# A change to a kernel

A Trainium2 kernel in raw Bass. Each change is traced through the code before it is run; then its result is given, and at the end why.

## The inputs

From the reference program:

~~~python
kernel_name = 'mk_flamingo_gated_d2_seqx_r8_eb0f34'
~~~

The reference program's inputs, by name, type and shape:

~~~text
x: float32 [64, 64, 256]
ctx_1024: float32 [64, 64, 128]
fside_BxSx2_0: float32 [64, 64, 2]
mask_BxS2_bf1: bool [64, 64]
g_xattn: float32 [2]
g_ffn: float32 [2]
L0_xattn_Wq: float32 [256, 256]
L0_xattn_Wkv: float32 [128, 512]
L0_xattn_Wout: float32 [256, 256]
L0_xattn_bout: float32 [256]
L0_ffn_router_weight: float32 [8, 256]
L0_ffn_gate_up_proj: float32 [8, 352, 256]
L0_ffn_down_proj: float32 [8, 256, 176]
L0_ffn_sh_gate_w: float32 [704, 256]
L0_ffn_sh_up_w: float32 [704, 256]
L0_ffn_sh_down_w: float32 [256, 704]
L0_ffn_shared_gate_w: float32 [1, 256]
L1_xattn_Wq: float32 [256, 2048]
L1_xattn_Wk: float32 [128, 1024]
L1_xattn_Wv: float32 [128, 1024]
L1_xattn_Wo: float32 [2048, 256]
L1_ffn_Wg1: float32 [8, 256]
L1_ffn_Wg2: float32 [8, 8]
L1_ffn_Wup: float32 [8, 128, 256]
L1_ffn_bup: float32 [8, 128]
L1_ffn_Wdown: float32 [8, 256, 128]
L1_ffn_bdown: float32 [8, 256]
~~~

## The kernel

This version passes the check below. Parts that the changes do not touch are left out, as marked.

~~~python
import concourse.bass as bass
from concourse import mybir
from contextlib import ExitStack
import numpy as np
F32 = mybir.dt.float32
FR = mybir.dt.float32r
I32 = mybir.dt.int32
U32 = mybir.dt.uint32
U8 = mybir.dt.uint8
ALU = mybir.AluOpType
ACT = mybir.ActivationFunctionType
AX_X = mybir.AxisListType.X
P = 128
ds = bass.ds
B, S, D = 64, 64, 256
CD = 128
T = B * S
NT = T // P
KT = D // P
H0, HD0 = 32, 8
HG = 4
H1, G1 = 16, 8
E = 8
# ... lines 24 to 31 left out
LOW = 32
KC = LOW + E + 1
START = 4
NA = 16
NF = 8
# ... lines 37 to 43 stand in the diff
REPEAT = 32
CLEAR = ROWS * D // NA // P // REPEAT
NX, NY = 4, 3
HALF = I_MOE // 2
# ... lines 48 to 53 left out
    body(0, first=True)
# ... lines 55 to 66 left out
    def loop(self, i, per, first=0):
# ... lines 68 to 71 left out
    def done(self, ins):
        ins.then_inc(self.sem, 1)
        self.n += 1
        return self.value()
# ... lines 76 to 79 left out
    def wait(self, value=None):
        self.eng.wait_ge(self.sem, self.value() if value is None else value)
def build(nc, a, out):
    with ExitStack() as ctx:
# ... lines 84 to 87 left out
        class Region:
            def __init__(self, at):
                self.at = self.last = at
            def take(self, name, *shape, dtype=F32, over=False):
                n = int(np.prod(shape))
                at = self.last if over else self.at
                t = nc.alloc_sbuf_tensor_at(name, [P, n], dtype, offset=FIRST + 4 * at)
                self.last, self.at = at, max(self.at, at + -(-n // 8) * 8)
                assert self.at <= WORDS, (name, self.at, WORDS)
                v = t[:, :]
                if len(shape) == 1:
                    return v
                names = "abcdef"[:len(shape)]
                return v.rearrange(f"p ({' '.join(names)}) -> p {' '.join(names)}",
                                   **{k: m for k, m in zip(names, shape)})
# ... lines 103 to 125 left out
        maskraw = keep.take("maskraw", S // 4)
# ... lines 127 to 144 left out
        ctxT_b = w1.take("ctxT_b", 4, S)
        mrow_raw = w1.take("mrow_raw", 4 * S)
        mrow = w1.take("mrow", 4 * S, dtype=FR)
        ones_raw = w1.take("ones_raw", P)
        ones = w1.take("ones", P, dtype=FR)
        maskrow = w1.take("maskrow", S)
# ... lines 151 to 155 left out
        cosT = r.take("cosT", NT, S)
        sinT = r.take("sinT", NT, S)
# ... lines 158 to 163 left out
        qs_a, qw_a, ks_a, kw_a = (r.take(n, HG, 2, S) for n in ("qs_a", "qw_a", "ks_a", "kw_a"))
        xn_a = qs_a.rearrange("p g t k -> p (g t k)").rearrange("p (t d) -> p t d", t=2)
        q_rot = r.take("q_rot", HG, 2, S)
        k_rot = r.take("k_rot", HG, 2, S)
        v_bd = r.take("v_bd", 2, 2, 2, 8, LOW)
        NK = 8
        k_hd = [r.take(f"k_hd{n}", HG, S) for n in range(NK)]
        NP = 4
        probs_a = [r.take(f"probs_a{n}", E, S) for n in range(NP)]
# ... lines 173 to 179 stand in the diff
        def ffn_region(n, chunks):
            r = Region(local)
            f = {}
            f["sel"] = r.take(f"sel{n}", chunks, P, dtype=FR)
            f["xn"] = r.take(f"xn{n}", FT, D)
            f["xh"], f["xl"] = zip(*(r.halves(f"xT{n}{m}", KT, FT * P) for m in range(2)))
            f["s"] = [r.take(f"s{n}{m}", FT * P) for m in range(2)]
            f["act"] = [r.take(f"act{n}{m}", FT * P) for m in range(3)]
            f["hh"] = [r.take(f"hh{n}{m}", FT * P, dtype=FR) for m in range(3)]
# ... lines 189 to 197 left out
        f1, _ = ffn_region(1, NC1)
# ... lines 199 to 214 left out
        halves0.append(r.halves("f0_xT1", KT, FT * P))
        f0["xh"], f0["xl"] = zip(*halves0)
        f0["s"] = [r.take(f"f0_s{n}", FT * P) for n in range(3)]
        f0["hh"] = [r.take(f"f0_hh{n}", FT * P, dtype=FR) for n in range(3)]
# ... lines 219 to 234 left out
        xgh, xgl = zip(*(r.halves(f"xg_T{n}", KT, P) for n in range(2)))
        hgh, hgl = zip(*(r.halves(f"hg_T{n}", 2, P) for n in range(2)))
# ... lines 237 to 249 left out
        qT = r.take("qT", 4, H1, S)
        cx_hi, cx_lo, cx_raw = r.split("cx", 4, CD)
        probs_b = [r.take(f"probs_b{n}", G1, S) for n in range(4)]
# ... lines 253 to 260 left out
        bank = [ctx.enter_context(nc.psum_tensor(f"bank{n}", [P, 512], F32)) for n in range(8)]
        tab = {k: nc.dram_tensor(f"{k}_table", (16, NT * S), F32).ap() for k in ("cos", "sin")}
        biases = nc.dram_tensor("mask_biases", (1, B * S), F32).ap()
        xs_dram = nc.dram_tensor("sorted_x", (ROWS, D), F32).ap()
        ys_dram = nc.dram_tensor("sorted_y", (NJ * P, D), F32).ap()
# ... lines 266 to 272 stand in the diff
        b_xn_ready b_xnT_psum b_xh_ready b_xl_ready b_ctx_loaded b_cx_loaded b_q_psum b_q_ready b_cxh b_cxl b_scores b_centred
        b_exp b_recip b_probs b_pT_psum b_pTh b_pTl b_o_psum b_oTh b_oTl b_y_psum b_resid b_mrow
        vector_steps scalar_steps out_stored passed
        g_xn_ready g_xT_psum g_xh_ready g_xl_ready g_logit_psum g_logit_copied g_back_psum g_delta_ready g_exp_ready
# ... lines 277 to 281 left out
        for ph in ("f1",):
# ... lines 283 to 286 left out
        started = dict(
            tensor="""a_xnT_psum a_q_psum a_k_psum a_v_psum a_scores a_pT_psum a_o_psum a_y_psum
                b_xnT_psum b_q_psum b_scores b_pT_psum b_o_psum b_y_psum
                f_xnT_psum f_logit_psum f_logitT_psum f_combT_psum f_gu_psum f_cb_psum f_down_done""",
# ... lines 291 to 298 stand in the diff
            for n in started[name].split():
                for ph in ("f1",) if n.startswith("f_") else (None,):
                    eng.sem_inc(s[n if ph is None else ph + n[1:]], START)
        def angles(table, i):
            return table[:, ds(i * 2, 2), :].rearrange("p t k -> p (t k)").unsqueeze(1).broadcast_to([P, HG, 2 * S])
        block = ctx.enter_context(nc.Block())
        @block.sync
        def _(sp):
# ... lines 307 to 324 left out
            for par in range(2):
                for hh in range(2):
                    sp.dma_start(wv0[:, par, 64 * hh:64 * hh + 64].rearrange("p (q m) -> p q m", q=4),
                                 a["wv0"].rearrange("p (r q h m) -> p r h q m", r=2, q=4, h=2)[:, par, hh]).then_inc(s["w0x_loaded"], 16)
            for j in range(4):
                for hh in range(2):
                    row = LOW * (2 * hh + j % 2)
                    sp.dma_start(wo0[LOW * j + 16 * hh:LOW * j + 16 * hh + 16, :, :],
# ... lines 333 to 335 left out
            for k, dst in (("cos", cosT), ("sin", sinT)):
                for b in range(2):
                    sp.dma_start(dst[64 * b:64 * b + 64, :, :].rearrange("p t c -> p (t c)"),
                                 tab[k][8 * b:8 * b + 8, :].unsqueeze(0).broadcast_to([8, 8, NT * S])).then_inc(
                        s["tables_loaded"], 16)
            sp.wait_ge(s["zeros_ready"], 2)
            with sp.Fori(0, NA) as i:
# ... lines 343 to 347 left out
                sp.dma_start(xs_dram.rearrange("r d -> (r d)")[ds(i * (ROWS * D // NA), ROWS * D // NA)].rearrange(
                    "(p r c) -> p r c", p=P, c=CLEAR), zeros.unsqueeze(1).broadcast_to([P, REPEAT, CLEAR])).then_inc(s["rows_cleared"], 16)
# ... lines 350 to 410 left out
            sp.dma_start(f1["rw_raw"].rearrange("p k m -> p (k m)"), a["rw1"]).then_inc(s["sel1_loaded"], 16)
            sp.dma_start(f1["wg2"][0:E, :], a["wg2"]).then_inc(s["sel1_loaded"], 16)
            sp.wait_ge(s["bd_cleared"], 1)
            sp.dma_start(f1["bd_raw"][0:KC, :], a["bdown"]).then_inc(s["sel1_loaded"], 16)
# ... lines 415 to 422 left out
        def _(pe):
            start(pe, "tensor")
            def split3(dst, lhs, rhs, start, stop):
                (lh, ll), (rh, rl) = lhs, rhs
                pe.matmul(dst, lh, rh, start=start, stop=False, skip_group_check=True)
                pe.matmul(dst, ll, rh, start=False, stop=False, skip_group_check=True)
# ... lines 429 to 435 stand in the diff
                pe.wait_ge(s["a_k_read"], START + i + 1)
                trb = bank[7][:, :].rearrange("p (k t c) -> p k t c", k=KT, t=2)
                for t in range(2):
                    for k in range(KT):
                        m = pe.transpose(trb[:, k, t, :], xn_a[:, t, k * P:(k + 1) * P], ident)
                m.then_inc(s["a_xnT_psum"], 1)
            def queries(i, half):
                pe.wait_ge(s["a_xnT_ready"], START + i + 1)
                qb = bank[7][:, :].rearrange("p (g t k) -> p g t k", g=HG, t=2)
                for g in (2 * half, 2 * half + 1):
                    for k in range(KT):
                        for b in range(2):
                            m = pe.matmul(qb[64 * b:64 * b + 64, g], wq0[:, k, 64 * g:64 * g + 64],
                                          xnT_a[:, k, :, 64 * b:64 * b + 64], start=(k == 0), stop=(k == KT - 1), skip_group_check=True)
                if half == 1:
                    m.then_inc(s["a_q_psum"], 1)
            def keys(i):
                pe.wait_ge(s["a_ctx_loaded"], i * 16 + 16)
                pe.wait_ge(s["a_q_read"], START + i)
# ... lines 455 to 460 left out
            def values(i):
                pe.wait_ge(s["a_v_ready"], START + i * 8)
                vb = bank[6][:, :].rearrange("p (b n) -> p b n", b=4)
                for b in range(4):
                    for par in range(2):
                        m = pe.matmul(vb[64 * par:64 * par + 64, b], ctxT_a[:, b // 2, 64 * (b % 2):64 * (b % 2) + 64],
                                      wv0[:, par, :], start=True, stop=True)
                m.then_inc(s["a_v_psum"], 1)
            def scores0(i, p):
                pe.wait_ge(s["a_khd_ready"], START + i * NS + 2 * p + 2)
                if p % 2 == 0:
                    pe.wait_ge(s["a_q_ready"], START + i * 2 + p // 2 + 1)
                pe.wait_ge(s["a_centred"], START + i * NS + 2 * p)
                for gg in range(2):
                    for hh in range(2):
                        for b in range(2):
                            rows = slice(64 * b + LOW * hh, 64 * b + LOW * hh + LOW)
                            m = pe.matmul(bank[hh][64 * b:64 * b + 64, gg * 256:gg * 256 + 256], q_rot[rows, 2 * (p % 2) + gg, p // 2, :],
                                          k_hd[2 * p + gg][rows].rearrange("p h k -> p (h k)"), start=True, stop=True, skip_group_check=True)
# ... lines 480 to 486 stand in the diff
                                     probs_a[n % NP].rearrange("p h k -> p (h k)")[:, j * P:(j + 1) * P], ident)
                m.then_inc(s["a_pT_psum"], 1)
            def outputs0(i, n):
                p, hh = n // 2, n % 2
                pe.wait_ge(s["a_pT_ready"], START + i * NS + n + 1)
                if n % 4 == 0:
                    pe.wait_ge(s["a_v_ready"], START + i * 8 + 4 + n)
                if hh == 0:
                    pe.wait_ge(s["a_oT_ready"], START + i * 4 + p)
                for b in range(2):
                    for j in range(4):
# ... lines 498 to 503 stand in the diff
                    return
                p = n // 2
                pe.wait_ge(s["a_oT_ready"], START + i * 4 + p + 1)
                if p % 2 == 0:
                    pe.wait_ge(s["a_resid"], START + i * 2 + p // 2)
                m = pe.matmul(bank[5][:, 0:D], oT_a[:, p, :], wo0[:, p % 2, :], start=(p % 2 == 0), stop=(p % 2 == 1))
                if p % 2 == 1:
                    m.then_inc(s["a_y_psum"], 1)
            def late(i, t, lag, step, first):
                if t >= lag:
                    step(i, t - lag)
                elif not first:
                    step(i - 1, t - lag + NS)
            def attend0(i, first=False, last=False):
# ... lines 518 to 524 stand in the diff
                        if t == 0:
                            keys(i + 1)
                        if t == 1:
                            turn_x(i + 1)
# ... lines 529 to 541 left out
            pe.wait_ge(s["a_resid"], START + NA * 2)
            pe.sem_inc(s["a_loop_done"], 1)
            def ffn(ph, f, chunks, hidden, gate, up, down, rows_last):
# ... lines 545 to 589 left out
                def spread(i, u, c):
# ... lines 591 to 596 left out
                    pe.matmul(bank[4][0:M, :], f["sel"][:, c, 0:M], f["cT"][u],
                              start=True, stop=True, skip_group_check=True).then_inc(s[f"{ph}_cb_psum"], 1)
                def down_part(i, u, c):
# ... lines 600 to 604 left out
                    for t in range(FT):
                        y = bank[5 + 2 * (t // 2)][:, (t % 2) * D:(t % 2 + 1) * D]
                        if c == 0 and not gated:
                            cols = f["cT"][u][:, t * P:(t + 1) * P]
                            pe.matmul(y, cols, f["bd_hi"], start=(t % 2 == 0), stop=False, skip_group_check=True)
                            pe.matmul(y, cols, f["bd_lo"], start=False, stop=False, skip_group_check=True)
                        m = split3(y, (f["hh"][c % 3][0:M, t * P:(t + 1) * P], f["hl"][c % 3][0:M, t * P:(t + 1) * P]),
# ... lines 612 to 643 left out
            def turn_g(i, k):
# ... lines 645 to 647 left out
                elif i:
# ... lines 649 to 685 left out
            def down_g(i, c):
# ... lines 687 to 691 left out
                for t in range(FT):
                    m = split3(bank[5 + 2 * (t // 2)][:, (t % 2) * D:(t % 2 + 1) * D],
                               (f0["hh"][n % 3][0:M, t * P:(t + 1) * P], f0["hl"][n % 3][0:M, t * P:(t + 1) * P]),
# ... lines 695 to 704 left out
            for i in range(NF):
                for t in range(NS0 + 3):
# ... lines 707 to 719 left out
                    elif t == 1:
# ... lines 721 to 820 left out
            def scores1(i, b):
# ... lines 822 to 826 left out
                pe.matmul(bank[b % 2][:, :].rearrange("p (g k) -> p g k", g=G1), ones,
                          mrow[:, b * S:(b + 1) * S].unsqueeze(1).broadcast_to([P, G1, S]),
                          start=True, stop=False, skip_group_check=True)
                for g in range(G1):
                    m = pe.matmul(bank[b % 2][:, g * S:(g + 1) * S], qT[:, b, 2 * g:2 * g + 2, :].rearrange("p h q -> p (h q)"),
                                  ctxT_b[:, b, :], start=False, stop=(g == G1 - 1), skip_group_check=True)
                m.then_inc(s["b_scores"], 1)
            def turn_probs1(i, b, last):
                pe.wait_ge(s["b_probs"], START + i * NB + b + 1)
# ... lines 836 to 844 left out
            def outputs1(i, b):
# ... lines 846 to 852 left out
                for n, (c, p) in enumerate(((cx_hi, pTh), (cx_lo, pTh), (cx_hi, pTl))):
                    for par in range(2):
                        rows = slice(64 * par, 64 * par + 64)
                        m = pe.matmul(bank[4 + par][:, :], c[rows, b, :], p[rows, :], start=(n == 0), stop=(n == 2), skip_group_check=True)
                        if n == 2:
                            m.then_inc(s["b_o_psum"], 1)
            def project1(i, t, half):
# ... lines 860 to 863 left out
                for h in range(8 * half, 8 * half + 8):
                    j, par, u = h // 4, (h // 2) % 2, h % 2
                    m = split3(bank[3][:, 0:D], (oTh[:, t, j, par, u, :], oTl[:, t, j, par, u, :]),
# ... lines 867 to 869 left out
            def attend1(i, first=False, last=False):
                def rest(step, *args):
                    if not first:
                        step(i - 1, *args)
                def ahead(step, *args):
                    if not last:
                        step(i + 1, *args)
# ... lines 877 to 915 left out
            ffn("f1", f1, NC1, HID1, None, (hi[0], lo[0]), (hi[1], lo[1]), None)
        @block.scalar
        def _(act):
# ... lines 919 to 923 left out
                act.activation(trig[:, 256 * n:256 * n + 256], ang[:, 256 * n:256 * n + 256], ACT.Sin).then_inc(s["trig_ready"], 1)
            def root(n):
                act.wait_ge(s["sd_wanted"], n + 1)
                act.activation(sd, sd, ACT.Sqrt).then_inc(s["sd_ready"], 1)
# ... lines 928 to 934 stand in the diff
                for t in range(2):
                    tile = ds(i * 2 + t, 1)
                    m = act.activation(xn_a[:, t, :], x[:, tile, :].rearrange("p a d -> p (a d)"), ACT.Identity,
                                       scale=rstd[:, tile], bias=nmr[:, tile])
                m.then_inc(s["a_xn_ready"], 1)
            def xT_copy(i):
                act.wait_ge(s["a_xnT_psum"], START + i + 1)
                act.wait_ge(s["a_q_psum"], START + i)
                act.activation(xnT_a.rearrange("p k t c -> p (k t c)"), bank[7][:, :], ACT.Copy).then_inc(s["a_xnT_ready"], 1)
            def v_copy(i, t, first=False):
                if t == 0:
                    act.wait_ge(s["a_v_psum"], START + i + 1)
                if not first:
                    act.wait_ge(s["a_o_psum"], START + i * NS - 4 + 4 * t)
                vb = bank[6][:, :].rearrange("p (t b h q d) -> p t h b q d", t=2, b=2, h=2, q=8)
                for par in range(2):
                    rows = slice(64 * par, 64 * par + 64)
                    for hh in range(2):
                        at = 16 * hh + 8 * par
                        act.activation(v_bd[rows, t, hh, :, :, at:at + HD0], vb[rows, t, hh], ACT.Copy).then_inc(s["a_v_ready"], 1)
            def pT_copy(i, n):
                act.wait_ge(s["a_pT_psum"], START + i * NS + n + 1)
# ... lines 957 to 980 stand in the diff
                        v_copy(i, 1, first)
                    if not last:
                        if t == 0:
                            norm0(i + 1)
                        if t == 1:
                            xT_copy(i + 1)
                    if t == 5:
                        act.wait_ge(s["w0f_loaded"], i * 16 + 32)
                        act.activation(w0_hi[:, ds(i * WS, WS)], w0_raw[:, ds(i * WS, WS)], ACT.Copy).then_inc(s["w0_hi"], 1)
            act.wait_ge(s["stats_ready"], 1)
# ... lines 991 to 993 left out
            def ffn(ph, f, chunks, hidden, gated):
                last = {c: (hidden - c * P if (c + 1) * P > hidden else P) for c in range(chunks)}
                NL = E + 1 if gated else E
                def xT_high(i, u, k):
                    act.wait_ge(s[f"{ph}_xnT_psum"], START + i * KT + k + 1)
                    act.activation(f["xh"][u][:, k, :], bank[6][:, :], ACT.Copy).then_inc(s[f"{ph}_xh_ready"], 1)
                def logits_copy(i, u):
                    act.wait_ge(s[f"{ph}_logit_psum"], START + i + 1)
                    act.activation(f["lT"][0:NL, :], bank[6][0:NL, :], ACT.Copy if gated else ACT.Tanh).then_inc(
# ... lines 1003 to 1006 left out
                def weights_high(i, u):
                    act.wait_ge(s[f"{ph}_combT_psum"], START + i + 1)
                    act.activation(f["cT"][u][0:NL, :], bank[6][0:NL, :], ACT.Copy).then_inc(s[f"{ph}_cTh_ready"], 1)
# ... lines 1010 to 1015 left out
                def high(i, c):
# ... lines 1017 to 1019 left out
                    act.activation(f["hh"][c % 3][0:M, :], f["act"][c % 3][0:M, :], ACT.Copy).then_inc(
# ... lines 1021 to 1046 left out
            def xh_g(i, k):
# ... lines 1048 to 1050 left out
                act.activation(f0["xh"][i % 2][:, k, :], bank[6][:, :], ACT.Copy).then_inc(s["g_xh_ready"], 1)
            def logits_g(i):
                act.wait_ge(s["g_logit_psum"], i + 1)
                act.activation(f0["lT"][0:E + 1, :], bank[6][0:E + 1, :], ACT.Copy).then_inc(s["g_logit_copied"], 1)
# ... lines 1055 to 1063 left out
            def high_g(i, c):
# ... lines 1065 to 1068 left out
                act.activation(f0["hh"][n % 3][0:M, :], f0["s"][n % 3][0:M, :], ACT.Copy).then_inc(s["g_hh_ready"], 1)
            def down_high(h):
                if h == 0:
                    act.wait_ge(s["dn_loaded"], 16 * DOWN_PIECES)
                act.activation(dn_hi[h], dn_raw[h], ACT.Copy).then_inc(s["dn_hi"], 1)
# ... lines 1074 to 1095 left out
            def xh_x0(j):
# ... lines 1097 to 1099 left out
                act.activation(xgh[j % 2].rearrange("p k t -> p (k t)"), bank[j % 2][:, 0:D], ACT.Copy).then_inc(s["x_xh_ready"], 1)
# ... lines 1101 to 1105 left out
            def hh_x0(j):
# ... lines 1107 to 1109 left out
                act.activation(hgh[j % 2][0:HALF].rearrange("p h t -> p (h t)"), bank[4 + j % 2][0:HALF, 0:2 * P], ACT.Copy).then_inc(
                    s["x_hh_ready"], 1)
            def y_x0(j):
# ... lines 1113 to 1115 left out
                act.activation(ys[j % NY], bank[6 + j % 2][:, 0:D], ACT.Copy).then_inc(s["x_y_ready"], 1)
# ... lines 1117 to 1126 left out
            for c in range(H1 // 2):
                act.wait_ge(s["m_psum"], c + 1)
                act.activation(m_hi[:, 2 * c:2 * c + 2].rearrange("p u k c -> p (u k c)"), bank[c % 4][:, :], ACT.Copy).then_inc(
                    s["scalar_steps"], 1)
            for c in range(H1 // 2):
                act.wait_ge(s["n_psum"], c + 1)
                act.activation(n_hi[:, 2 * c:2 * c + 2, :].rearrange("p u n -> p (u n)"), bank[4 + c % 4][:, :],
                               ACT.Copy).then_inc(s["scalar_steps"], 1)
            NB = 4
            SCALE1 = float(CD) ** -0.5
            def xT_high1(i):
                act.wait_ge(s["b_xnT_psum"], START + i + 1)
                act.wait_ge(s["b_q_psum"], START + i * 8)
                act.activation(xh_b.rearrange("p k t -> p (k t)"), bank[2][:, :], ACT.Copy).then_inc(s["b_xh_ready"], 1)
            def q_copy(i, c):
                act.wait_ge(s["b_q_psum"], START + i * 8 + c + 1)
                act.wait_ge(s["b_scores"], START + i * NB)
                act.activation(qT[:, :, 2 * c:2 * c + 2, :].rearrange("p b h q -> p h b q"),
                               bank[6 + c % 2][:, :].rearrange("p (h b q) -> p h b q", h=2, b=4), ACT.Copy).then_inc(
                    s["b_q_ready"], 1)
            def pth(i, b):
                act.wait_ge(s["b_pT_psum"], START + i * NB + b + 1)
                act.wait_ge(s["b_o_psum"], START + i * NB * 2 + 2 * b)
                act.activation(pTh, bank[2][:, :], ACT.Copy).then_inc(s["b_pTh"], 1)
            def oth(i, b):
                if b % 2 == 0:
                    act.wait_ge(s["b_y_psum"], START + i * 2 + b // 2 - 1)
                for par in range(2):
                    act.wait_ge(s["b_o_psum"], START + i * NB * 2 + 2 * b + par + 1)
                    act.activation(oTh[:, b // 2, :, par, :, (b % 2) * S:(b % 2 + 1) * S],
                                   bank[4 + par][:, :].rearrange("p (j u q) -> p j u q", j=4, u=2), ACT.Copy).then_inc(
                        s["b_oTh"], 1)
            def attend1(i, first=False, last=False):
# ... lines 1160 to 1172 left out
                act.activation(cx_hi, cx_raw, ACT.Copy).then_inc(s["b_cxh"], 1)
# ... lines 1174 to 1193 left out
            oth(NA - 1, 3)
            root(1)
            ffn("f1", f1, NC1, HID1, False)
        @block.gpsimd
# ... lines 1198 to 1203 stand in the diff
            WS = W0N // NA
            AHEAD = 6
            def heads(i, m, first=False):
                p = m // 2
                if m == 0:
                    pool.wait_ge(s["a_k_ready"], START + i + 1)
                if not first:
                    pool.wait_ge(s["a_scores"], START + i * NS + 2 * p + 2 - NS)
                pool.tensor_tensor(k_hd[m], k_rot[:, 2 * (p % 2) + m % 2, p // 2, :].unsqueeze(1).broadcast_to([P, HG, S]),
                                   headmask[:, 0:HG].unsqueeze(2).broadcast_to([P, HG, S]), ALU.mult).then_inc(s["a_khd_ready"], 1)
            def bias(i):
                pool.wait_ge(s["a_xn_ready"], START + i + 1)
                pool.tensor_tensor(x[:, ds(i * 2, 2), :], x[:, ds(i * 2, 2), :],
                                   gbout.unsqueeze(1).broadcast_to([P, 2, D]), ALU.add).then_inc(s["a_bias"], 1)
# ... lines 1218 to 1222 left out
            def keys_in(i):
                sine(i, kw_a, "a_k_swapped", "a_k_turned")
                pool.wait_ge(s["a_khd_ready"], START + i * NS)
                pool.wait_ge(s["a_k_turned"], START + i + 1)
                pool.wait_ge(s["a_k_read"], START + i + 1)
                pool.tensor_tensor(k_rot, ks_a, kw_a, ALU.add).then_inc(s["a_k_ready"], 1)
            def queries_in(i, t, first=False):
                if t == 0:
                    sine(i, qw_a, "a_q_swapped", "a_q_turned")
                    pool.wait_ge(s["a_q_turned"], START + i + 1)
                    pool.wait_ge(s["a_q_read"], START + i + 1)
                if not first:
                    pool.wait_ge(s["a_scores"], START + i * NS - 4 + 4 * t)
# ... lines 1236 to 1244 stand in the diff
                        heads(i + 1, n + AHEAD - NS)
                    if n == 1 and not last:
                        keys_in(i + 1)
                    if n == 2 and not last:
# ... lines 1249 to 1300 left out
            for i in range(NA):
                for b in range(NB):
                    pool.wait_ge(s["b_recip"], START + i * NB + b + 1)
                    pool.tensor_tensor(probs_b[b], probs_b[b], rs_b[:, b, :].unsqueeze(2).broadcast_to([P, G1, S]),
                                       ALU.mult).then_inc(s["b_probs"], 1)
# ... lines 1306 to 1308 left out
            pool.memset(f1["bd_raw"], 0.0).then_inc(s["bd_cleared"], 1)
            pool.memset(f1["sel"].bitcast(F32), 0.0).then_inc(s["sel_cleared"], 1)
            pool.wait_ge(s["sel_cleared"], 1)
            pool.dma_start(f1["sel"][0:KC].rearrange("p c m -> p (c m)"), a["sel1"]).then_inc(s["sel1_cast"], 16)
        @block.vector
        def _(ve):
# ... lines 1315 to 1319 left out
            for n in range(2):
                w = slice(256 * n, 256 * n + 256)
                st.done(ve.tensor_scalar(ang[:, w], pos, tiny[:, n:n + 1], tiny[:, 2 + n:3 + n], ALU.mult, ALU.add))
                st.wait()
                st.done(ve.tensor_scalar(turn[:, w], ang[:, w], 1.0 / TWO_PI, ROUND, ALU.mult, ALU.add))
# ... lines 1325 to 1327 left out
                st.done(ve.tensor_tensor(ang[:, w], ang[:, w], turn[:, w], ALU.add))
                st.wait()
                ve.tensor_scalar(ang[:, w], ang[:, w], PI, -PI, ALU.min, ALU.max).then_inc(s["trig_wanted"], 1)
            ve.tensor_tensor(headmask[:, 0:HG], headmask[:, 0:HG], headmask[:, HG:E], ALU.add).then_inc(s["gbout_ready"], 1)
# ... lines 1332 to 1351 left out
            def stats(n):
                ve.tensor_scalar(sd, mv[:, :, 1], LN_EPS, None, ALU.add).then_inc(s["sd_wanted"], 1)
                ve.wait_ge(s["sd_ready"], n + 1)
                st.done(ve.reciprocal(rstd, sd))
# ... lines 1356 to 1358 left out
            def normalise(dst, tile):
                return ve.tensor_scalar(dst, x[:, ds(tile, 1), :], rstd[:, ds(tile, 1)], nmr[:, ds(tile, 1)], ALU.mult, ALU.add)
            def rsqrt(r, shift, at, count):
# ... lines 1362 to 1365 left out
                st.done(ve.tensor_scalar(v, var, LN_EPS, None, ALU.add))
# ... lines 1367 to 1369 left out
                st.done(ve.tensor_scalar(guess.bitcast(I32), guess.bitcast(I32), -1.0, float(0x5F3759DF), ALU.mult, ALU.add))
                st.wait()
                for step in range(3):
# ... lines 1373 to 1376 left out
                    st.done(ve.tensor_scalar(part, part, -0.5, 1.5, ALU.mult, ALU.add))
                    st.wait()
                    st.done(ve.tensor_tensor(r if step == 2 else guess, guess, part, ALU.mult))
# ... lines 1380 to 1391 left out
            ve.sem_inc(s["stats_ready"], 1)
            NS = 8
# ... lines 1394 to 1400 left out
            def queries(i):
                rope(i, "a_q_psum", qs_a, qw_a, "a_q_read", "a_q_swapped")
            def keys(i):
                ve.wait_ge(s["a_k_ready"], START + i)
                rope(i, "a_k_psum", ks_a, kw_a, "a_k_read", "a_k_swapped")
            def largest0(i, n):
# ... lines 1407 to 1423 stand in the diff
                xt = x[:, ds(i * 2 + u, 1), :].rearrange("p a d -> p (a d)")
                ve.scalar_tensor_tensor(out=xt, in0=bank[5][:, 0:D], scalar=gates[:, 0:1], in1=xt,
                                        op0=ALU.mult, op1=ALU.add).then_inc(s["a_resid"], 1)
            def attend0(i, first=False, last=False):
                for p in range(NS // 2):
# ... lines 1429 to 1443 stand in the diff
                        if not last:
                            keys(i + 1)
                    if p == 1 and not last:
                        queries(i + 1)
                    if p == 2 and not first:
                        resid0(i - 1, 1)
# ... lines 1450 to 1457 stand in the diff
            queries(0)
            attend0(0, first=True)
            with ve.Fori(1, NA - 1) as i:
                st.loop(i, STEPS["a"], 1)
# ... lines 1462 to 1466 left out
            def split_router(f, n, loads, bias):
                ve.wait_ge(s[f"sel{n}_loaded"], loads)
                parts = [tuple(f[f"rw_{k}"] for k in ("hi", "lo", "raw"))]
                if bias:
                    parts.append(tuple(f[f"bd_{k}"] for k in ("hi", "lo", "raw")))
# ... lines 1472 to 1481 left out
            def ffn(ph, f, chunks, hidden, gated, gate, out_stats):
# ... lines 1483 to 1513 left out
                def weights(i, u):
                    ve.wait_ge(s[f"{ph}_exp_ready"], START + i + 1)
                    st.done(ve.tensor_scalar(f["wt"], f["ed"], 0.5, 0.5, ALU.mult, ALU.add))
                    st.done(ve.tensor_scalar(f["w2"], f["ed"][:, :, 0:1], -0.5, 0.5, ALU.mult, ALU.add))
# ... lines 1518 to 1526 left out
                    st.done(ve.tensor_tensor(f["comb"][:, :, 0:E], f["comb"][:, :, 0:E], f["c2"], ALU.add))
                    st.wait()
                    ve.sem_inc(s[f"{ph}_comb_ready"], 1)
                def weights_low(i, u):
                    ve.wait_ge(s[f"{ph}_cTh_ready"], START + i + 1)
                    ve.tensor_tensor(f["cT"][u][LOW:LOW + NL, :], bank[6][0:NL, :], f["cT"][u][0:NL, :],
# ... lines 1533 to 1555 left out
                def low(i, c):
                    M = last[c]
                    ve.wait_ge(s[f"{ph}_hh_ready"], START + i * chunks + c + 1)
                    ve.tensor_tensor(f["hl"][c % 3][0:M, :], f["act"][c % 3][0:M, :], f["hh"][c % 3][0:M, :],
                                     ALU.subtract).then_inc(s[f"{ph}_hl_ready"], 1)
                def block_(i, u, more):
# ... lines 1562 to 1583 left out
                    for y in range(2):
                        xt = x[:, ds(i * FT + 2 * y, 2), :].rearrange("p a d -> p (a d)")
                        st.done(ve.scalar_tensor_tensor(out=xt, in0=bank[5 + 2 * y][:, :], scalar=gates[:, gate:gate + 1], in1=xt,
                                                        op0=ALU.mult, op1=ALU.add))
# ... lines 1588 to 1597 left out
                with ve.Fori(0, NF // 2 - 1) as j:
                    st.loop(j, STEPS[ph])
# ... lines 1600 to 1615 left out
            st.done(ve.tensor_tensor_scan(below, every, ident, 0.0, ALU.mult, ALU.add))
# ... lines 1617 to 1652 left out
            def counts_g(i):
# ... lines 1654 to 1659 left out
                for c in range(TOP):
                    st.done(ve.tensor_tensor(own[:, c], iota8.unsqueeze(1).broadcast_to([P, FT, E]),
                                             f0["ixf"][:, :, c:c + 1].broadcast_to([P, FT, E]), ALU.is_equal))
                st.wait()
                st.done(ve.tensor_tensor(f0["cnt"], own[:, 0], own[:, 1], ALU.add))
                st.wait()
                for t in range(FT):
                    st.done(ve.tensor_tensor(f0["acc"][:, t + 1, :], f0["acc"][:, t, :], f0["cnt"][:, t, :], ALU.add))
                    st.wait()
                ve.sem_inc(s["g_counted"], 1)
            def weights_g(i):
                ve.wait_ge(s["g_exp_ready"], i + 1)
                for c in range(TOP):
                    st.done(ve.tensor_scalar(wts[:, c, tiles_of(i)], f0["ed"][:, :, 0], f0["hg"][:, c:c + 1], f0["hg"][:, 0:1],
                                             ALU.mult, ALU.add))
                st.done(ve.tensor_scalar(f0["sg"][:, tiles_of(i)], f0["ed"][:, :, 1], f0["hg"][:, 0:1], f0["hg"][:, 0:1],
                                         ALU.mult, ALU.add))
            def slots_g(i):
                ve.wait_ge(s["g_place_psum"], i + 1)
                st.done(ve.tensor_tensor(f0["pos"], bank[4][:, 0:FT * E].rearrange("p (t e) -> p t e", t=FT),
                                         capacity.unsqueeze(1).broadcast_to([P, FT, E]), ALU.add))
                st.wait()
                for c in range(TOP):
                    st.done(ve.tensor_tensor(f0["at"][:, c], f0["own"][:, c, tiles_of(i), :], f0["pos"], ALU.mult))
# ... lines 1684 to 1713 left out
                st.done(ve.tensor_reduce(f0["first"], past, AX_X, ALU.add))
# ... lines 1715 to 1737 left out
            def low_g(i, c):
                n, M = i * NS0 + c, width[c]
                ve.wait_ge(s["g_hh_ready"], n + 1)
                ve.tensor_tensor(f0["hl"][n % 3][0:M, :], f0["s"][n % 3][0:M, :], f0["hh"][n % 3][0:M, :], ALU.subtract).then_inc(
# ... lines 1742 to 1872 left out
            def resid1(i, t):
                ve.wait_ge(s["b_y_psum"], START + i * 2 + t + 1)
                xt = x[:, ds(i * 2 + t, 1), :].rearrange("p a d -> p (a d)")
                ve.scalar_tensor_tensor(out=xt, in0=bank[3][:, 0:D], scalar=gates[:, 2:3], in1=xt,
                                        op0=ALU.mult, op1=ALU.add).then_inc(s["b_resid"], 1)
# ... lines 1878 to 1888 left out
            def otl(i, b):
                for par in range(2):
                    ve.wait_ge(s["b_oTh"], START + i * NB * 2 + 2 * b + par + 1)
                    cols = slice((b % 2) * S, (b % 2 + 1) * S)
                    ve.tensor_tensor(oTl[:, b // 2, :, par, :, cols],
                                     bank[4 + par][:, :].rearrange("p (j u q) -> p j u q", j=4, u=2),
                                     oTh[:, b // 2, :, par, :, cols], ALU.subtract).then_inc(s["b_oTl"], 1)
# ... lines 1896 to 2046 left out
~~~

## The check

Each version is built for the chip and then run in the instruction-level simulator with its race detector on. The run must end, and the outputs must be finite and agree with the reference within bounds. A version can fail by a data race, a semaphore race, a deadlock, NaN or inf, wrong values, a read of memory that it has not written, or a refusal by the build. The simulator fills memory that was never written with NaN and refuses most reads of bytes that still belong to an earlier tile.

## Change 1, to the kernel above

~~~diff
--- before.py
+++ after.py
@@ -37,7 +37,7 @@
 FT = NT // NF
 SLOTS = {"f0": dict(norm=0, t0=1, t1=2, logits=3, back=4, largest=4, weigh=5, place=7),
          "f1": dict(norm=0, t0=1, t1=3, logits=4, back=5, largest=5, weigh=6, weights=8)}
-STEPS = {"a": 16, "b": 41, "f1": 58}
+STEPS = {"a": 12, "b": 41, "f1": 58}
 TOP = 2
 NJ = TOP * NT + E - 1
 ROWS = E * T + E * P
@@ -173,7 +173,8 @@
         pT_a = [r.take(f"pT_a{n}", 4, P) for n in range(2)]
         oT_a = r.take("oT_a", HG, P)
         rm_a = r.take("rm_a", 2, E)
-        rs_a = r.take("rs_a", 4, E)
+        inv_a = r.take("inv_a", P)
+        total_a = r.take("total_a", 2, LOW)
         zeros = r.take("zeros", CLEAR)
         pos, ang, turn, trig = (probs_a[n].rearrange("p a b -> p (a b)") for n in range(4))
         pos = pos[:, 0:256]
@@ -266,7 +267,7 @@
         names = """x0_loaded x1_loaded x2_loaded x3_loaded const_loaded w0x_loaded w0f_loaded tables_stored tables_loaded
         gates_ready sd_wanted sd_ready zeros_ready gbout_ready trig_wanted trig_ready
         a_xn_ready a_xnT_psum a_xnT_ready a_ctx_loaded a_q_psum a_k_psum a_v_psum a_q_read a_k_read w0_hi a_bias
-        a_v_ready a_k_ready stats_ready a_q_swapped a_k_swapped a_q_turned a_k_turned a_q_ready a_khd_ready a_scores a_centred a_exp a_recip a_probs a_pT_psum a_pT_ready
+        a_v_ready a_k_ready stats_ready a_q_swapped a_k_swapped a_q_turned a_k_turned a_q_ready a_khd_ready a_scores a_centred a_exp a_pT_psum a_pT_ready
         a_o_psum a_oT_ready a_y_psum a_resid a_loop_done
         sel0_loaded sel1_loaded sel1_cast sel_cleared bd_cleared w1_loaded o1_loaded m_psum m_copied n_psum n_copied w0_split w1_split rw_split
         mask_ready biases_stored valid_psum
@@ -291,8 +292,8 @@
             scalar="""a_q_ready a_oT_ready a_xnT_ready a_v_ready a_exp a_pT_ready w0_hi
                 b_xh_ready b_cxh b_q_ready b_exp b_pTh b_oTh
                 f_xh_ready f_logit_copied f_exp_ready f_silu f_cTh_ready f_hh_ready""",
-            gpsimd="a_q_turned a_k_turned a_khd_ready a_probs a_bias b_probs",
-            vector="""a_xn_ready a_k_ready a_q_swapped a_k_swapped a_q_read a_k_read a_centred a_recip a_resid
+            gpsimd="a_q_turned a_k_turned a_khd_ready a_bias b_probs",
+            vector="""a_xn_ready a_k_ready a_q_swapped a_k_swapped a_q_read a_k_read a_centred a_resid
                 b_xn_ready b_xl_ready b_cxl b_mrow b_centred b_recip b_pTl b_oTl b_resid
                 f_xn_ready f_xl_ready f_delta_ready f_comb_ready f_cTl_ready f_scaled f_hl_ready f_resid""")
         def start(eng, name):
@@ -429,7 +430,7 @@
                 return pe.matmul(dst, lh, rl, start=False, stop=stop, skip_group_check=True)
             pe.wait_ge(s["const_loaded"], 144)
             pe.wait_ge(s["w0x_loaded"], 240)
-            pe.wait_ge(s["zeros_ready"], 2)
+            pe.wait_ge(s["zeros_ready"], 7)
             NS = 8
             def turn_x(i):
                 pe.wait_ge(s["a_xn_ready"], START + i + 1)
@@ -480,7 +481,7 @@
                         if gg == 1:
                             m.then_inc(s["a_scores"], 1)
             def turn_probs(i, n):
-                pe.wait_ge(s["a_probs"], START + i * NS + n + 1)
+                pe.wait_ge(s["a_exp"], START + i * NS + n + 1)
                 pe.wait_ge(s["a_pT_ready"], START + i * NS + n - 1)
                 for j in range(4):
                     m = pe.transpose(bank[2 + n % 2][:, j * P:(j + 1) * P],
@@ -498,6 +499,9 @@
                         m = pe.matmul(bank[4][32 * j:32 * j + 32, 64 * b:64 * b + 64],
                                       v_bd[:, p // 2, hh, b, 4 * (p % 2) + j, :],
                                       pT_a[n % 2][:, j, 64 * b:64 * b + 64], start=(hh == 0 and b == 0), stop=(hh == 1), skip_group_check=True)
+                for j in range(4):
+                    m = pe.matmul(bank[4][32 * j:32 * j + 32, P:2 * P], total_a[:, hh, :], pT_a[n % 2][:, j, :],
+                                  start=False, stop=(hh == 1), skip_group_check=True)
                 m.then_inc(s["a_o_psum"], 1)
             def project0(i, n):
                 if n % 2 == 0:
@@ -518,7 +522,7 @@
                 for t in range(NS + 5 if last else NS):
                     if t % 2 == 1 and t + 1 < NS:
                         scores0(i, (t + 1) // 2)
-                    for lag, step in ((3, turn_probs), (4, outputs0), (5, project0)):
+                    for lag, step in ((2, turn_probs), (3, outputs0), (5, project0)):
                         if t - lag < NS:
                             late(i, t, lag, step, first)
                     if not last:
@@ -928,7 +932,7 @@
             root(0)
             NS = 8
             SCALE0 = float(HD0) ** -0.5
-            act.wait_ge(s["zeros_ready"], 2)
+            act.wait_ge(s["zeros_ready"], 7)
             WS = W0N // NA
             def norm0(i):
                 act.wait_ge(s["a_q_ready"], START + i * 2)
@@ -957,24 +961,16 @@
                 act.wait_ge(s["a_o_psum"], START + i * NS + n - 1)
                 act.activation(pT_a[n % 2].rearrange("p j c -> p (j c)"), bank[2 + n % 2][:, :], ACT.Copy).then_inc(
                     s["a_pT_ready"], 1)
-            def pair_out(i, p):
-                act.wait_ge(s["a_o_psum"], START + i * NS + 2 * p + 2)
-                act.wait_ge(s["a_y_psum"], START + i * 2 + p // 2 - 1)
-                act.activation(oT_a[:, p, :], bank[4][:, 0:P], ACT.Copy).then_inc(s["a_oT_ready"], 1)
             def attend0(i, first=False, last=False):
                 for t in range(NS + 5 if last else NS):
-                    if t >= 6 and t % 2 == 0:
-                        pair_out(i, (t - 6) // 2)
-                    elif t < 6 and t % 2 == 0 and not first:
-                        pair_out(i - 1, t // 2 + 1)
                     if t < NS:
                         act.wait_ge(s["a_centred"], START + i * NS + t + 1)
                         act.activation(probs_a[t % NP], probs_a[t % NP], ACT.Exp, scale=SCALE0).then_inc(s["a_exp"], 1)
-                    if t >= 3:
-                        if t - 3 < NS:
-                            pT_copy(i, t - 3)
+                    if t >= 2:
+                        if t - 2 < NS:
+                            pT_copy(i, t - 2)
                     elif not first:
-                        pT_copy(i - 1, t - 3 + NS)
+                        pT_copy(i - 1, t - 2 + NS)
                     if t == 0:
                         v_copy(i, 0, first)
                     if t == 4:
@@ -1198,6 +1194,13 @@
         def _(pool):
             start(pool, "gpsimd")
             pool.memset(zeros, 0.0).then_inc(s["zeros_ready"], 1)
+            pool.memset(total_a, 0.0).then_inc(s["zeros_ready"], 1)
+            pool.wait_ge(s["zeros_ready"], 2)
+            for hh in range(2):
+                for par in range(2):
+                    at = 16 * hh + 8 * par
+                    pool.memset(total_a[64 * par:64 * par + 64, hh, at:at + HD0], 1.0).then_inc(s["zeros_ready"], 1)
+                    pool.wait_ge(s["zeros_ready"], 3 + 2 * hh + par)
             pool.memset(v_bd, 0.0).then_inc(s["zeros_ready"], 1)
             pool.wait_ge(s["const_loaded"], 144)
             NS = 8
@@ -1236,9 +1239,6 @@
                 pool.tensor_tensor(q_rot[:, :, t, :], qs_a[:, :, t, :], qw_a[:, :, t, :], ALU.add).then_inc(s["a_q_ready"], 1)
             def attend0(i, first=False, last=False):
                 for n in range(NS):
-                    pool.wait_ge(s["a_recip"], START + i * NS + n + 1)
-                    pool.tensor_tensor(probs_a[n % NP], probs_a[n % NP], rs_a[:, n % 4, :].unsqueeze(2).broadcast_to([P, E, S]),
-                                       ALU.mult).then_inc(s["a_probs"], 1)
                     if n + AHEAD < NS:
                         heads(i, n + AHEAD, first)
                     elif not last:
@@ -1407,17 +1407,17 @@
                 ve.wait_ge(s["a_scores"], START + i * NS + n + 1)
                 return st.done(ve.tensor_reduce(rm_a[:, n % 2, :], bank[n % 2][:, :].rearrange("p (h k) -> p h k", h=E),
                                                 AX_X, ALU.max))
-            def sums0(i, n):
-                ve.wait_ge(s["a_exp"], START + i * NS + n + 1)
-                return st.done(ve.tensor_reduce(rs_a[:, n % 4, :], probs_a[n % NP], AX_X, ALU.add))
             def centre0(i, n, maximum):
                 ve.wait_ge(s["a_pT_psum"], START + i * NS + n - NP + 1)
                 st.wait(maximum)
                 ve.tensor_tensor(probs_a[n % NP], bank[n % 2][:, :].rearrange("p (h k) -> p h k", h=E),
                                  rm_a[:, n % 2, :].unsqueeze(2).broadcast_to([P, E, S]), ALU.subtract).then_inc(s["a_centred"], 1)
-            def recip0(i, n, total):
-                st.wait(total)
-                ve.reciprocal(rs_a[:, n % 4, :], rs_a[:, n % 4, :]).then_inc(s["a_recip"], 1)
+            def weigh0(i, p):
+                ve.wait_ge(s["a_o_psum"], START + i * NS + 2 * p + 2)
+                st.done(ve.reciprocal(inv_a, bank[4][:, P:2 * P]))
+                ve.wait_ge(s["a_y_psum"], START + i * 2 + p // 2 - 1)
+                st.wait()
+                ve.tensor_tensor(oT_a[:, p, :], bank[4][:, 0:P], inv_a, ALU.mult).then_inc(s["a_oT_ready"], 1)
             def resid0(i, u):
                 ve.wait_ge(s["a_bias"], START + i + 1)
                 ve.wait_ge(s["a_y_psum"], START + i * 2 + u + 1)
@@ -1429,15 +1429,10 @@
                     most = [largest0(i, 2 * p + hh) for hh in range(2)]
                     for hh in range(2):
                         centre0(i, 2 * p + hh, most[hh])
-                    totals = []
-                    if p:
-                        totals.append((i, 2 * p - 1))
+                    if p >= 2:
+                        weigh0(i, p - 2)
                     elif not first:
-                        totals.append((i - 1, NS - 1))
-                    totals.append((i, 2 * p))
-                    sums = [sums0(*u) for u in totals]
-                    for u, total in zip(totals, sums):
-                        recip0(*u, total)
+                        weigh0(i - 1, p + 2)
                     if p == 0:
                         if not first:
                             resid0(i - 1, 0)
@@ -1450,8 +1445,9 @@
                     if p == 2 and last:
                         stats_g(0)
                 if last:
-                    recip0(i, NS - 1, sums0(i, NS - 1))
+                    weigh0(i, 2)
                     resid0(i, 0)
+                    weigh0(i, 3)
                     resid0(i, 1)
             ve.wait_ge(s["tables_loaded"], 64)
             keys(0)
~~~

### Trace

1. The hunks, in order.
- `STEPS["a"]` goes from 16 to 12 (vector step count per trip).
- `rs_a` (32 words) goes; `inv_a` (128) and `total_a` (64) arrive.
- Semaphores `a_recip` and `a_probs` leave the names and the start lists.
- The PE and ACT `zeros_ready` waits go from 2 to 7.
- `turn_probs` waits on `a_exp`.
- `outputs0` adds four matmuls into bank 4, columns 128-255.
- PE lags go from 3, 4, 5 to 2, 3, 5.
- ACT loses `pair_out`, and its `pT_copy` lag goes from 3 to 2.
- Pool gains memsets of `total_a` and loses the probability multiply.
- Vector loses `sums0` and `recip0` and gains `weigh0`, which now increments `a_oT_ready`.

2. Step count. A middle trip has eight `largest0` and four `weigh0`, each with one `st.done`: 8+4 = 12. The old trip had eight maxima plus 1+2+2+2 sums and the carried one, 8+8 = 16, so `rope`, `centre0` and `resid0` add none. The first body now makes 8+2 = 10, the last 8+4+2 = 14 and those of `stats_g(0)`; both lie outside `Fori(1, NA - 1)`. The body of `loop` is left out; its per-trip argument agrees with the count.

3. Space. Growth is 192-32 = 160 words, 640 bytes per partition. The total cannot be formed because several takes and `FIRST` are left out. `zeros` follows and moves up; all access goes by name.

4. Is `total_a` written before it is read? Pool: `zeros` makes 1, the full memset 2, and `wait_ge(2)` precedes the four partial memsets. Those make 3, 4, 5, 6, with waits 3+2*hh+par = 3, 4, 5, 6. `v_bd` makes 7. PE waits 7, so both the zeros and the ones are complete. The GPSIMD warning that consecutive instructions are not a barrier is met by wait 2. SP still waits 2: that needs both of the first two memsets, since the third increment is held behind the value 2. `zeros` is therefore written. ACT waits 7 before it writes into `v_bd`. This closes.

5. Are the ones in the right places? `v_copy` puts head values at rows 64·par, columns `16 * hh + 8 * par` to +8. `total_a` uses the same rows and columns. `turn_probs` makes pT row 64·par+k of chunk j, column 64b+q. The product on partition 32j+16hh+8par+d, column 64b+q is the sum over k for that same head and query. The ranges 0-7, 8-15, 16-23, 24-31 fill all 32 rows, so no total is zero after hh=1.

6. Does PSUM accumulation hold? The Trainium skill's PSUM page says a first matmul clears the written bits of the whole bank on the quadrants it touches. In `outputs0`, `start=(hh == 0 and b == 0)` clears quadrant j for each of the four j while b=0. The b=1 matmuls find clear bits and overwrite. The totals come after both b loops with `start=False`: at hh=0 they overwrite clear columns 128-255, at hh=1 they add. No start occurs between the hh=0 and hh=1 groups in quadrant j. Output is 256 columns of 512, within one bank; operands are fp32 in SBUF. The increment moved to the last total matmul; the tensor page says matmuls complete in program order, so it covers the earlier ones.

7. Bank 4 across engines. `weigh0(i,p)` waits `a_o_psum` START+8i+2p+2, both halves. The next group, at hh=0, waits `a_oT_ready` START+4i+p, which is incremented by the multiply after the reciprocal. No ACT read of bank 4 remains in the printed steps of `attend0`. Each of the two vector instructions has one PSUM tensor input, as allowed.

8. `inv_a`. The reciprocal writes it, `st.wait()` follows, then the multiply reads it, so the read-after-write has its semaphore. May the next reciprocal overwrite too early? It waits for outputs of pair p+1, whose hh=0 waits for `a_oT_ready` of pair p, which the multiply raises. Closed by `pe.wait_ge(s["a_oT_ready"], START + i * 4 + p)`.

9. `oT_a[:, p]` overwrite. The wait is `a_y_psum` START+2i+p//2-1. For i=3, p=2 that is START+6, the sixth projection, (2, half 1), which covers pairs 2 and 3 of trip 2. Correct. For i=0, p=0 the value is 3, below START.

10. Does `a_oT_ready` now have two incrementing engines in a racing way? ACT still gives START in its list, vector gives the rest. The first vector increment follows `a_o_psum`, which follows `a_pT_ready` START+1, which ACT raises after its own start. PE's first wait for START precedes those outputs in its stream. A wait for START+1 can only be met by ACT's 4 and vector's first. Closed.

11. `probs_a` slots. `centre0(n)` waits for `a_pT_psum` n-3, the transpose of n-4; ACT takes exp after `a_centred`; PE transposes after `a_exp`. The removed sum and multiply were the only other users between. Closed.

12. Deadlock, middle trip i.
- PE t=0: turn 6, outputs 5, project 3 of i-1, then `keys(i+1)`. Vector chunk 0 then runs `weigh0(i-1,2)`, `resid0(i-1,0)`, `keys`.
- PE t=1: scores 1, turn 7, outputs 6 (needs that `weigh0`, which precedes keys). ACT `pT_copy(6)` runs at its t=0, before `norm0`.
- PE t=2: turn 0, outputs 7, project 5 (resid 0 done).
- PE t=3: scores 2 needs chunk 1's centres; outputs(i,0) needs `weigh0(i-1,3)`, which precedes `queries(i+1)` in chunk 1 and needs outputs 7 from t=2.
- PE t=4: outputs 1, project 7; then chunk 2 has `weigh0(i,0)` and `resid0(i-1,1)`.
- PE t=5: outputs 2 needs `weigh0(i,0)`; scores 3 needs chunk 2 too.
- PE t=7: outputs 4 needs `weigh0(i,1)`, chunk 3, whose outputs 3 was at t=6.
No cycle. The places of `values` and `queries` on PE are left out.

13. ACT order. At t, exp(t) then copy t-2; `a_o_psum` n-1 means outputs n-2, at PE t-1. `v_copy(i,1)` at t=4 waits START+8i, outputs 7 at PE t=2. Closed.

14. Last trip. PE runs to t=12: turn 7 at 9, outputs 7 at 10, project 7 at 12. Vector: `weigh0(2)`, `resid0(0)`, `weigh0(3)`, `resid0(1)`. Project 5 waits for `resid0(0)`, whose `a_y_psum` wait needs only project 3. It ends.

15. Pool without `a_recip`. `heads` waits on `a_scores` before reuse of `k_hd`, `queries_in` on `a_scores`, `keys_in` on `a_khd_ready`, `bias` on `a_xn_ready`. Each write that reuses a buffer carries its own wait. What Pool does after the attention loop is left out; earlier it left the loop before PE finished as well.

16. Nothing found fails. The riskiest access is the accumulation of totals in bank 4 beside the outputs, closed by the single start per quadrant with the totals issued after it, and by the `a_oT_ready` wait. The forecast is a pass; what remains is the unseen space total and left-out lines.

Verdict before the run: it passes the check (chance of passing: 86 in 100).

### Result

The version passed the check. It also gave the right result on a Trainium2 chip.

## Why change 1 passed

A near version failed with a data race:

~~~text
RaceCondition: Serialization hazard (Pool instruction with Q7 core 0 writing SBUF partitions 64-79 then Pool instruction with Q7 core 4 writing SBUF partitions 64-79): the earlier instruction is Pool instruction #10 and engine Pool is only synchronized with Pool instructions through #6 when the current instruction issues; two Q7 cores both reading, or both writing, the same 16 SBUF partitions at the same time can corrupt data and hang the Pool engine (seen on trn2 hardware). Make the Pool engine wait for the earlier instruction's completion before it issues the current one.
Earlier instruction:
[cut]
~~~

From that version to this one:

~~~diff
--- before.py
+++ after.py
@@ -1201,4 +1201,5 @@
                     at = 16 * hh + 8 * par
                     pool.memset(total_a[64 * par:64 * par + 64, hh, at:at + HD0], 1.0).then_inc(s["zeros_ready"], 1)
+                    pool.wait_ge(s["zeros_ready"], 3 + 2 * hh + par)
             pool.memset(v_bd, 0.0).then_inc(s["zeros_ready"], 1)
             pool.wait_ge(s["const_loaded"], 144)
~~~

The easiest place to break is the run of Pool memsets that fills `total_a`. The rule, from the message: two Q7 cores writing the same 16 partitions must be separated by a wait for the earlier instruction, since the overlap can corrupt data and hang Pool. A Pool memset's cores count from its start partition.

With `par` = 1 the slice starts at 64, so core 0 writes partitions 64-79. The next full-height write, `pool.memset(v_bd, 0.0)`, starts at 0, so core 4 writes 64-79. The near version has no wait between them; likely its pair is the last partial memset, #10, and the `v_bd` memset. Synchronization through #6 fits `pool.wait_ge(s["zeros_ready"], 2)`, the four partial memsets being #7 to #10.

The passing version adds `pool.wait_ge(s["zeros_ready"], 3 + 2 * hh + par)`, with values 3, 4, 5, 6. At 6 every partial memset is complete before `v_bd` is written. The reverse pair, the full `total_a` memset before the partial ones, is kept apart by the wait for 2.

Elsewhere, the totals accumulate in bank 4 behind one start per quadrant, and `a_oT_ready` holds the next pair back.

The trace in hindsight. The forecast was right. Step 4 came nearest: it recounts the waits as 3, 4, 5, 6 but uses them only to show that `total_a` is written before PE reads it. Its "is met by wait 2" is false: the near version keeps that wait and races, so the wait for 6 before `v_bd` is needed too. Step 16 accordingly names bank 4 as riskiest and passes over this place.

The middle-trip count in step 2 and the counts in steps 9, 12, 13 and 14 agree with the code. Steps 2, 3, 12 and 15 rested partly on left-out lines; the passing run settles the space, the step count of 12 and the absence of deadlock in the simulator. The chip gave the right result in its run.

To carry over. When Pool memsets on a partition slice starting at 64 are added beside full-height ones, map each instruction's cores from its own start partition, and check for a completion wait between neighbours whose different cores touch the same 16 partitions.
